# A change to a kernel

A Trainium2 kernel in raw Bass. Each change is traced through the code before it is run; then its result is given, and at the end why.

## The inputs

From the reference program:

~~~python
kernel_name = 'mk_recurrent_d2_jaxref_r8_f7e1cc'
~~~

The reference program's inputs, by name, type and shape:

~~~text
L0_attn_x: float32 [4, 256, 256]
L0_attn_Wq: float32 [256, 256]
L0_attn_Wk: float32 [256, 256]
L0_attn_Wv: float32 [256, 256]
L0_attn_Wo: float32 [256, 256]
L0_ffn_router_weight: float32 [16, 256]
L0_ffn_router_bias: float32 [16]
L0_ffn_gate_up_proj: float32 [16, 256, 512]
L0_ffn_gate_up_proj_bias: float32 [16, 512]
L0_ffn_down_proj: float32 [16, 256, 256]
L0_ffn_down_proj_bias: float32 [16, 256]
L1_attn_Wqk: float32 [256, 256]
L1_attn_bqk: float32 [256]
L1_attn_Wv: float32 [256, 256]
L1_attn_bv: float32 [256]
L1_attn_Wu: float32 [256, 256]
L1_attn_bu: float32 [256]
L1_attn_Wo: float32 [256, 256]
L1_attn_bo: float32 [256]
L1_attn_ln_g: float32 [256]
L1_attn_ln_b: float32 [256]
L1_ffn_router_w: float32 [256, 32]
L1_ffn_w_gate: float32 [32, 256, 96]
L1_ffn_w_up: float32 [32, 256, 96]
L1_ffn_w_down: float32 [32, 96, 256]
L1_ffn_ws_gate: float32 [256, 512]
L1_ffn_ws_up: float32 [256, 512]
L1_ffn_ws_down: float32 [512, 256]
~~~

## The kernel

This version passes the check below. Parts that the changes do not touch are left out, as marked.

~~~python
import concourse.bass as bass
from concourse import mybir
from contextlib import ExitStack
P = 128
D = 256
KD = D // P
TOK = 1024
NTT = TOK // P
# ... lines 9 to 16 stand in the diff
LIMIT, ALPHA = 7.0, 1.702
EPS = 1e-5
def tiles_needed(experts):
    n = TOK * TOPK // P + experts - 1
# ... lines 21 to 27 stand in the diff
    p, f = np.arange(P)[:, None], np.arange(P)[None, :]
    c[:, C_ID:C_ID + P] = p == f
    c[:, C_IOTA:C_IOTA + P] = f
    c[:, C_TOK:C_TOK + NTT] = p + P * np.arange(NTT)[None, :]
    c[:, C_MASK:C_MASK + P] = np.where(f > p, MASKED, 0.0)
    c[:, C_TRI:C_TRI + P] = p < f
    c[:, C_BD:C_BD + P] = p // DH == f // DH
    half = DH // 2
    freq = (np.float32(1.0) / np.float32(10000.0) ** (np.arange(half, dtype=np.float32) / np.float32(half))).astype(np.float32)
# ... lines 37 to 49 stand in the diff
        def sb(name, shape, dt=f32):
            return ctx.enter_context(nc.sbuf_tensor(name, shape, dt))
        def sem(name):
            return ctx.enter_context(nc.semaphore(name))
        xn_dram = [nc.dram_tensor(f"xn_rows{n}", (TOK, D), f32, kind="Internal").ap() for n in (0, 1)]
        ys_dram = [nc.dram_tensor(f"sorted_rows{n}", (nt * P, D), f32, kind="Internal").ap()
                   for n, nt in ((0, NT0), (1, NT1))]
        cst = sb("cst", [P, C_END])
        ident = cst[:, C_ID:C_ID + P]
# ... lines 59 to 62 left out
        ident_bf = sb("ident_bf", [P, P], bf16)
        mask_bf = sb("mask_bf", [P, P], bf16)
        tri_bf = sb("tri_bf", [P, P], bf16)
        ones_bf = sb("ones_bf", [P, P], bf16)
        ones_e = sb("ones_e", [P, E1])
# ... lines 68 to 81 left out
        wo0_sb = sb("wo0", [P, KD, D])
        b768_sb = sb("b768", [P, 3 * D])
        lnb_sb = sb("lnb", [P, D])
        wr0_sb = sb("wr0", [P, KD, E0])
        wr1_sb = sb("wr1", [P, KD, E1])
        rb0_sb = sb("rb0", [P, E0])
        gub_bf = sb("gub_bf", [96, 2 * F0], bf16)
# ... lines 89 to 110 stand in the diff
        ubuf = til[:, 2048:2560].rearrange("p (s n) -> p s n", s=2)
        sig = til[:, 2560:3072].rearrange("p (s n) -> p s n", s=2)
# ... lines 113 to 121 stand in the diff
        fbuf = til[:, 3584:4096].rearrange("p (s n) -> p s n", s=2)
        fsig = til[:, 4096:4608].rearrange("p (s n) -> p s n", s=2)
        rou = sb("rou", [P, 3584])
        oh = rou[:, 0:512].bitcast(bf16)
        sl4 = rou[:, 512:1536]
# ... lines 127 to 135 stand in the diff
        s1r = big[:, 4096:6144].rearrange("p (t n) -> p t n", t=NTT)
        rowtmp = big[:, 6144:10240].rearrange("p (w t n) -> p w t n", w=2, t=NTT)
        bnst = sb("bnst", [P, NTT, 6])
# ... lines 139 to 155 left out
        slotu = [sb(f"slotu{n}", [P, NTT * TOPK], u32) for n in (0, 1)]
# ... lines 157 to 159 left out
        gidx = sb("gidx", [P, NT1], u32)
        wtile = sb("wtile", [P, NT1])
        texf = sb("texf", [P, NT1])
        texi = sb("texi", [P, NT1], i32)
# ... lines 164 to 171 stand in the diff
            "cst_in", "x_in", "wr_in", "bias_in", "wqkv_in", "experts0_in", "experts1_in", "wqvu1_in",
            "small1_in", "tables1_in"))
        s_cbf = sem("casts_done")
# ... lines 175 to 179 left out
        class Layer:
            def __init__(self, n):
# ... lines 182 to 214 left out
                self.y_ready = sem(f"weighted_ready{n}")
                self.y_stored = [sem(f"weighted_stored{n}_{j}") for j in range(4)]
                self.icol4 = sem(f"index_rows{n}")
                self.cg_full = [sem(f"four_rows{n}_{j}") for j in range(2)]
                self.cg_read = sem(f"four_rows_read{n}")
                self.f_ready = sem(f"expert_sum_ready{n}")
# ... lines 221 to 233 stand in the diff
            "ln1_var", "ln1_sd", "a1_ready", "a1T_done", "a1T_ready", "wo1_done", "s1_ready",
            "shared_up_done", "shared_sig", "shared_ready", "shared_down_done"))
# ... lines 236 to 253 stand in the diff
            sp.dma_start(xr[:, :, :], x.rearrange("(t p) d -> p t d", p=P)).then_inc(s_x, 16)
            sp.dma_start(cst[:, :], consts).then_inc(s_cst, 16)
            sp.dma_start(wr0_sb[:, :, :], wr0).then_inc(s_wr, 16)
            sp.dma_start(rb0_sb[:, :], rb0.partition_broadcast(P)).then_inc(s_wr, 16)
            sp.dma_start(wqkv_sb[:, :, :], wqkv0).then_inc(s_wqkv, 16)
            sp.dma_start(wo0_sb[:, :, :], wo0).then_inc(s_wqkv, 16)
            for j in range(3):
                sp.dma_start(gub_f[32 * j:32 * j + E0, :], gub0).then_inc(s_bias, 16)
                sp.dma_start(dnb_f[32 * j:32 * j + E0, :], dnb0).then_inc(s_bias, 16)
            sp.dma_start(wr1_sb[:, :, :], wr1).then_inc(s_small1, 16)
            sp.dma_start(b768_sb[:, :], b768.partition_broadcast(P)).then_inc(s_small1, 16)
            sp.dma_start(lnb_sb[:, :], lnrow[1:2, :].partition_broadcast(P)).then_inc(s_small1, 16)
            def store_xn(s):
                for i in range(NTT):
                    sp.wait_ge(s.xn_ready, i + 1)
                    sp.dma_start(xn_dram[s.n][i * P:(i + 1) * P, :], xn[:, i, :]).then_inc(s.xn_stored, 16)
            def store_tiles(s):
                rows = ys_dram[s.n].rearrange("(t p) d -> t p d", p=P)
                with sp.Fori(0, s.NT // 4) as g:
                    for j in range(4):
                        t = g * 4 + j
                        sp.wait_ge(s.y_ready, t + 1)
                        sp.dma_start(rows[t], ybuf[:, j, :]).then_inc(s.y_stored[j], 16)
            store_xn(L[0])
            sp.wait_ge(L[0].qkv_done, NTT)
# ... lines 279 to 286 stand in the diff
            sp.dma_start(wsdn_sb, wsdn).then_inc(s_tab1, 16)
            sp.dma_start(wo1_sb, wo1).then_inc(s_tab1, 16)
            sp.dma_start(lng_sb, lnrow[0:1, :].partition_broadcast(P)).then_inc(s_tab1, 16)
            sp.dma_start(bo1_sb, bo1.partition_broadcast(P)).then_inc(s_tab1, 16)
            store_xn(L[1])
            store_tiles(L[1])
            for i in range(NTT):
                sp.wait_ge(L[1].g_done, i + 1)
                sp.dma_start(out[i * P:(i + 1) * P, :], xr[:, i, :]).then_inc(s_out, 16)
            sp.wait_ge(s_out, 16 * NTT)
        @block.gpsimd
        def _(po):
            chain = [0]
            def link(ins):
                chain[0] += 1
                ins.then_inc(s_pool, 1)
                po.wait_ge(s_pool, chain[0])
            held = po.alloc_register("held")
            po.reg_mov(held, 0)
            def here():
                po.reg_add(held, held, 0)
            def gather_tiles(s):
                ge(po, s.xn_stored, 16 * NTT)
                po.wait_ge(s.idx_ready, 1)
                def one(t, j):
                    if not isinstance(t, int) or t >= 4:
                        po.wait_ge(s.xgT_done, t - 3)
                    po.tensor_copy(idxs[:, j:j + 1], gidx[:, bass.ds(t, 1)]).then_inc(s.icol, 1)
                    po.wait_ge(s.icol, t + 1)
                    here()
# ... lines 317 to 327 stand in the diff
                po.tensor_copy(idx4[:, j, :], slotu[s.n][:, bass.ds(i * TOPK, TOPK)]).then_inc(s.icol4, 1)
                po.wait_ge(s.icol4, i + 1)
                here()
                for k in range(TOPK):
                    po.indirect_dma_start(cg[:, j, k, :], None, ys_dram[s.n],
                                          bass.IndirectOffsetOnAxis(ap=idx4[:, j, k:k + 1], axis=0))\
                      .then_inc(s.cg_full[j], 16)
            def tiles_stored(s):
                for j in range(4):
                    po.wait_ge(s.y_stored[j], 16 * (s.NT // 4))
            link(po.memset(gub_bf[:, :], 0.0))
            link(po.memset(dnb_bf[:, :], 0.0))
            po.wait_ge(s_bias, 96)
            for full, part, n in ((gub_f, gub_bf, 2 * F0), (dnb_f, dnb_bf, D)):
                for j in range(3):
                    rows = slice(32 * j, 32 * j + E0)
                    for m in range(j):
                        link(po.tensor_copy(bsp[rows, 0:n], full[rows, :]))
                        link(po.tensor_tensor(full[rows, :], full[rows, :], bsp[rows, 0:n], ALU.subtract))
# ... lines 347 to 388 stand in the diff
                gather_back(L[1], i, i % 2)
        @block.scalar
        def _(ac):
# ... lines 392 to 407 left out
            def tiles(s):
# ... lines 409 to 426 left out
                def weigh(t, j):
                    ac.wait_ge(s.y_done, t + 1)
                    if not isinstance(t, int) or t >= 4:
                        ac.wait_ge(s.y_stored[j], (t - j) * 4)
                    ac.activation(ybuf[:, j, :], ps[:, 6 + j % 2, 0:D], ACT.Copy, scale=wtile[:, bass.ds(t, 1)])\
                      .then_inc(s.y_ready, 1)
                run_tiles(ac, s, (turn, gate, None, weigh))
            norm_and_turn(L[0])
            def qkv0(i):
# ... lines 436 to 470 stand in the diff
                b0 = 4 + 2 * (i % 2)
                ac.activation(att[:, 0:6144].rearrange("p (w t n) -> p w t n", w=3, t=NTT)[:, :, i, :],
                              psf[:, b0 * 512:b0 * 512 + 3 * D].rearrange("p (w n) -> p w n", w=3), ACT.Copy)\
                  .then_inc(L[1].qkv_read, 1)
# ... lines 475 to 480 left out
            ac.activation(rowtmp[:, 0, :, :], v1r, ACT.Sigmoid).then_inc(s_e, 1)
            ac.wait_ge(s_z, 2)
            ac.activation(rowtmp[:, 1, :, :], u1r, ACT.Sigmoid).then_inc(s_e, 1)
# ... lines 484 to 518 left out
        def _(pe):
# ... lines 520 to 536 left out
            def project(s, i):
# ... lines 538 to 544 left out
                b0 = 4 + 2 * (i % 2)
# ... lines 546 to 569 left out
            def tiles(s):
                pe.wait_ge(s.idx_ready, 1)
                pe.wait_ge(s.qkv_read, NTT * (2 if s.n == 0 else 1))
                if s.n == 0:
# ... lines 574 to 580 stand in the diff
                    pe.wait_ge(s.xg_full[j], (t + (4 - j)) * 4)
                    if not isinstance(t, int) or t >= 2:
                        pe.wait_ge(s.xgT_ready, t - 1)
                    for k in range(KD):
                        mm = pe.transpose(ps[:, j % 2, k * P:(k + 1) * P], xg[:, j, k * P:(k + 1) * P], ident)
                    mm.then_inc(s.xgT_done, 1)
                def up(t, j):
# ... lines 588 to 590 left out
                    b0, w = 2 + j % 2, 2 * s.F
# ... lines 592 to 626 left out
            for i in range(NTT):
                place(L[0], i)
                if i in (1, 3, 5):
# ... lines 630 to 698 stand in the diff
            rank(L[1])
            for i in range(2, 5):
# ... lines 701 to 706 left out
            pe.wait_ge(L[1].y_ready, NT1)
# ... lines 708 to 774 left out
        def _(ve):
            chain = [0]
            def link(ins):
                chain[0] += 1
                ins.then_inc(s_dve, 1)
                ve.wait_ge(s_dve, chain[0])
            def normalise(s):
                for i in range(NTT):
                    if s.n == 0 or i == 0:
                        pass
                    ins = ve.bn_stats(bnst[:, i, :], xr[:, i, :])
                link(ins)
                for i in range(NTT):
                    ins = ve.bn_aggr(mv[:, i, :], bnst[:, i, :])
# ... lines 789 to 795 left out
            def route(s):
                E, NT = s.E, s.NT
# ... lines 798 to 806 left out
                for i in range(NTT):
                    ins = ve.max(top[:, i, :], lg[:, i, :])
# ... lines 809 to 811 left out
                for i in range(NTT):
                    ins = ve.max_index(topi[:, i, :], top[:, i, :], lg[:, i, :])
# ... lines 814 to 853 left out
                half = NT // 2
# ... lines 855 to 867 left out
            def tiles(s):
                F = s.F
                def gate(t, j):
# ... lines 871 to 880 left out
                    else:
                        ve.wait_ge(s.sig_ready, t + 1)
                        ve.tensor_tensor(gbuf[:, j % 2, 0:F], sig[:, j % 2, 0:F], g, ALU.mult).then_inc(s.h1_ready, 1)
# ... lines 884 to 886 left out
                    if s.n == 0:
                        ve.tensor_tensor(hbuf[:, j % 2, :], ubuf[:, j % 2, :], sig[:, j % 2, :], ALU.mult).then_inc(s.h_ready, 1)
                    else:
                        ve.tensor_tensor(hbuf[:, j % 2, 0:F], gbuf[:, j % 2, 0:F], u, ALU.mult).then_inc(s.h_ready, 1)
                def turned(t, j):
                    ve.wait_ge(s.hT_done, t + 1)
                    if not isinstance(t, int) or t >= 2:
                        ve.wait_ge(s.y_done, t - 1)
                    ve.tensor_copy(hT[0:s.FP, j % 2, 0:s.KF, :],
# ... lines 896 to 902 stand in the diff
                ve.tensor_copy(dst[:, :], cst[:, c:c + P]).then_inc(s_cbf, 1)
            ve.wait_ge(s_x, 16)
            ve.wait_ge(s_wr, 32)
# ... lines 906 to 949 stand in the diff
            def table(lo):
                return b768_sb[:, lo:lo + D].unsqueeze(1).broadcast_to([P, NTT, D])
            ve.wait_ge(L[1].qkv_read, NTT)
            ve.wait_ge(s_small1, 48)
            ve.tensor_tensor(v1r, v1r, table(D), ALU.add).then_inc(s_z, 1)
            ve.tensor_tensor(u1r, u1r, table(2 * D), ALU.add).then_inc(s_z, 1)
            ve.tensor_tensor(q1r, q1r, table(0), ALU.add).then_inc(s_z, 1)
            ve.wait_ge(s_z, 3)
            ve.wait_ge(s_e, 1)
            ve.tensor_tensor(v1r, v1r, rowtmp[:, 0, :, :], ALU.mult).then_inc(s_row1, 1)
            ve.wait_ge(s_e, 2)
            link(ve.tensor_tensor(u1r, u1r, rowtmp[:, 1, :, :], ALU.mult))
            def shared(h, m):
# ... lines 963 to 967 left out
                ve.tensor_tensor(shg[:, m, :], shs[:, n % 2, :], ps[:, 2 + n % 2, :], ALU.mult).then_inc(s_shr, 1)
# ... lines 969 to 972 left out
            link(ve.tensor_scalar(rowtmp[:, 0, :, :], rowtmp[:, 0, :, :], 1.0, -1.0, ALU.min, ALU.add))
            ve.scalar_tensor_tensor(out=q1r, in0=q1r, scalar=0.0, in1=rowtmp[:, 0, :, :], op0=ALU.max, op1=ALU.add)\
              .then_inc(s_row1, 1)
            def stats(i):
# ... lines 977 to 982 stand in the diff
                    ve.wait_ge(s_o1, 2 * b - 2)
                ve.tensor_tensor(kvb[:, b % 2, :, :], ps[:, 6 + b % 2, 0:D].rearrange("p (g n) -> p g n", g=2),
                                 bdiag.unsqueeze(1).broadcast_to([P, 2, P]), ALU.mult).then_inc(s_kvr, 1)
# ... lines 986 to 988 left out
            for i in range(NTT):
                ins = ve.bn_aggr(mv[:, i, :], bnst[:, i, :])
            link(ins)
            ve.tensor_scalar(sd[:, :], mv[:, :, 1], EPS, None, ALU.add).then_inc(s_ln1, 1)
# ... lines 993 to 1020 left out
def kernel(**inputs):
# ... lines 1022 to 1025 left out
    def rows(w):
# ... lines 1027 to 1062 left out
~~~

## The check

Each version is built for the chip and then run in the instruction-level simulator with its race detector on. The run must end, and the outputs must be finite and agree with the reference within bounds. A version can fail by a data race, a semaphore race, a deadlock, NaN or inf, wrong values, a read of memory that it has not written, or a refusal by the build. The simulator fills memory that was never written with NaN and refuses most reads of bytes that still belong to an earlier tile.

## Change 1, to the kernel above

~~~diff
--- before.py
+++ after.py
@@ -9,8 +9,8 @@
 TOPK = 4
 HEADS, DH = 16, 16
 BATCH, SEQ = 4, 256
-PAIRS = 8
-MASKED = -1.0e30
+HALF = 8
+MASKED = 1.0e30
 E0, F0 = 16, 256
 E1, F1 = 32, 96
 SH = 512
@@ -21,7 +21,7 @@
     return -(-n // 4) * 4
 NT0, NT1 = tiles_needed(E0), tiles_needed(E1)
 C_ID, C_IOTA, C_TOK, C_MASK, C_TRI, C_BD, C_COS, C_SIN, C_PMOD, C_END = (
-    0, 128, 256, 264, 392, 520, 648, 680, 712, 713)
+    0, 128, 256, 264, 392, 520, 648, 712, 776, 777)
 def constants():
     import numpy as np
     c = np.zeros((P, C_END), np.float32)
@@ -37,13 +37,15 @@
     for t in range(SEQ // P):
         ang = ((p + t * P).astype(np.float32) * freq[None, :]).astype(np.float32)
         co, si = np.cos(ang), np.sin(ang)
-        c[:, C_COS + DH * t:C_COS + DH * (t + 1)] = np.concatenate([co, co], axis=1)
-        c[:, C_SIN + DH * t:C_SIN + DH * (t + 1)] = np.concatenate([-si, si], axis=1)
+        for w, scale in ((0, -np.float32(DH) ** -0.5), (1, 1.0)):
+            at = 2 * DH * t + DH * w
+            c[:, C_COS + at:C_COS + at + DH] = np.concatenate([co, co], axis=1) * np.float32(scale)
+            c[:, C_SIN + at:C_SIN + at + DH] = np.concatenate([-si, si], axis=1) * np.float32(scale)
     c[:, C_PMOD:C_PMOD + 1] = p % 32
     return c
 def build_program(nc, x, consts, wqkv0, wo0, wr0, rb0, gub0, dnb0, gu0, dn0,
                   wqvu1, b768, wo1, lnrow, bo1, wr1, gu1, dn1, wsgu, wsdn, out):
-    f32, bf16, i32, u32 = mybir.dt.float32, mybir.dt.bfloat16, mybir.dt.int32, mybir.dt.uint32
+    f32, f32r, bf16, i32, u32 = mybir.dt.float32, mybir.dt.float32r, mybir.dt.bfloat16, mybir.dt.int32, mybir.dt.uint32
     ALU, ACT, AX = mybir.AluOpType, mybir.ActivationFunctionType, mybir.AxisListType
     ctx = ExitStack()
     with ctx:
@@ -89,22 +91,18 @@
         dnb_bf = sb("dnb_bf", [96, D], bf16)
         xr = sb("xr", [P, NTT, D])
         xn = sb("xn", [P, NTT, D])
-        att = sb("att", [P, 9856])
+        att = sb("att", [P, 8192])
+        til = sb("til", [P, 5120])
         qk_raw = att[:, 0:4096].rearrange("p (t n) -> p t n", t=NTT)
-        v_aug = att[:, 4096:6272].rearrange("p (t h d) -> p t h d", t=NTT, h=HEADS)
-        stage0 = 6272
-        xnT0 = att[:, stage0:stage0 + 2048].rearrange("p (k t) -> p k t", k=KD)
-        qst = att[:, 6272:7296].rearrange("p (t a n) -> p t a n", t=2, a=2)
-        kst = att[:, 7296:7808].rearrange("p (t n) -> p t n", t=2)
-        qTs = att[:, 7808:8832].rearrange("p (a g t) -> p a g t", a=2, g=2)
-        kTs = att[:, 8832:9344].rearrange("p (g t) -> p g t", g=2)
-        ost = att[:, 9344:9856].rearrange("p (t n) -> p t n", t=2)
+        v_rows = att[:, 4096:6144].rearrange("p (t n) -> p t n", t=NTT)
+        xnT0 = att[:, 6144:8192].rearrange("p (k t) -> p k t", k=KD)
+        parts = [a.rearrange("p (t w h n) -> p t w h n", t=2, w=2, h=HALF) for a in (att[:, 6144:8192], til[:, 0:2048])]
+        ost = xn[:, 6:7, :].rearrange("p o (t n) -> p (o t) n", t=2)
         q1r, v1r, u1r = (att[:, 2048 * n:2048 * (n + 1)].rearrange("p (t n) -> p t n", t=NTT)
                          for n in range(3))
-        kvb = att[:, 6144:6656].rearrange("p (s g n) -> p s g n", s=2, g=2)
-        xnT1 = att[:, 6656:8704].rearrange("p (k t) -> p k t", k=KD)
+        kvb = til[:, 4608:5120].rearrange("p (s g n) -> p s g n", s=2, g=2)
+        xnT1 = att[:, 6144:8192].rearrange("p (k t) -> p k t", k=KD)
         q1T = xn[:, :, :].rearrange("p t n -> p (t n)").rearrange("p (g t) -> p g t", g=2)
-        til = sb("til", [P, 5120])
         xg = til[:, 0:1024].rearrange("p (s n) -> p s n", s=4)
         xgT = til[:, 1024:1536].rearrange("p (s k t) -> p s k t", s=2, k=KD)
         gbuf = til[:, 1536:2048].rearrange("p (s n) -> p s n", s=2)
@@ -113,9 +111,13 @@
         hbuf = til[:, 3072:3584].rearrange("p (s n) -> p s n", s=2)
         hT = til[:, 3584:4096].rearrange("p (s k t) -> p s k t", s=2, k=KD)
         ybuf = til[:, 4096:5120].rearrange("p (s n) -> p s n", s=4)
-        pr = til[:, 0:1536].rearrange("p (s m n) -> p s m n", s=2, m=2)
-        prT = til[:, 1536:3072].rearrange("p (s m n) -> p s m n", s=2, m=2)
-        g0r = til[:, 3072:5120].rearrange("p (t n) -> p t n", t=NTT)
+        pr = til[:, 2048:2816].rearrange("p (s n) -> p s n", s=2)
+        prT = til[:, 2816:3584].rearrange("p (s n) -> p s n", s=2)
+        otb = til[:, 3584:4096]
+        oTs = xn[:, 4:6, :]
+        fsum = til[:, 4608:5120].rearrange("p (t n) -> p t n", t=2)
+        ftanh = xn[:, 0:2, :]
+        fsil = xn[:, 2:4, :]
         shg = til[:, 0:2048].rearrange("p (m t) -> p m t", m=4)
         shs = til[:, 2048:3072].rearrange("p (s t) -> p s t", s=2)
         a1T = til[:, 3072:3584].rearrange("p (s k t) -> p s k t", s=2, k=KD)
@@ -127,9 +129,11 @@
         amat = rou[:, 1536:2560].rearrange("p (s k n) -> p s k n", s=2, k=TOPK)
         bmat = rou[:, 2560:3584].rearrange("p (s k n) -> p s k n", s=2, k=TOPK)
         cg = rou[:, 0:2048].rearrange("p (s k n) -> p s k n", s=2, k=TOPK)
+        csum0 = til[:, 4096:4608]
         csum = rou[:, 2048:2560]
+        vst = rou[:, 2048:3072].rearrange("p (s t h d) -> p s t h d", s=2, t=2, h=HALF)
         cf = rou[:, 2560:3072].rearrange("p (s n) -> p s n", s=2)
-        rtmp = rou[:, 3072:3584].rearrange("p (h d) -> p h d", d=DH)
+        rtmp = rou[:, 3072:3584].rearrange("p (w h d) -> p w h d", w=2, d=DH)
         gub_f, dnb_f, bsp = til[0:96, 0:512], til[0:96, 512:768], til[0:96, 768:1024].bitcast(bf16)
         sh1r = big[:, 0:2048].rearrange("p (t n) -> p t n", t=NTT)
         a1r = big[:, 2048:4096].rearrange("p (t n) -> p t n", t=NTT)
@@ -164,8 +168,9 @@
         selc = sb("selc", [96, NT0], bf16)
         idxs = sb("idxs", [P, 4], u32)
         idx4 = sb("idx4", [P, 2, TOPK], u32)
-        mxs = sb("mxs", [P, 2, 4])
-        rec = sb("rec", [P, 2, HEADS])
+        stk = sb("stk", [P, 2, 2, SEQ])
+        mxs = sb("mxs", [P, 4, 2])
+        rec = sb("rec", [P, 2, HALF])
         ps = ctx.enter_context(nc.psum_tensor("ps", [P, 8, 512], f32))
         psf = ps[:, :, :].rearrange("p b n -> p (b n)")
         s_cst, s_x, s_wr, s_bias, s_wqkv, s_w0, s_w1, s_wqvu1, s_small1, s_tab1 = map(sem, (
@@ -221,13 +226,14 @@
                 self.fsig_ready = sem(f"expert_sum_sigmoid{n}")
                 self.g_done = sem(f"block_rows_ready{n}")
         L = [Layer(0), Layer(1)]
-        s_rope, s_qkT, s_qkTr, s_sc, s_mx, s_sub, s_exp, s_pT, s_pTr, s_pv, s_rec, s_on, s_oT, s_oTr, s_wo, s_s = map(sem, (
-            "rope_done", "qkT_done", "qkT_read", "scores_done", "max_ready", "shifted_ready", "probs_ready",
-            "probsT_done", "probsT_ready", "pv_done", "recip_ready", "attn_ready", "attnT_done", "attnT_ready",
-            "wo_done", "s_ready"))
+        (s_rope, s_hl, s_hi, s_vst, s_vz, s_stkT, s_stk, s_sc, s_mx, s_exp, s_pT, s_pTr, s_pv, s_otr, s_oa, s_rec, s_on,
+         s_oT, s_oTr, s_wo, s_s, s_fp, s_f, s_fe, s_sil) = map(sem, (
+            "rope_done", "parts_ready", "high_parts_ready", "v_columns_ready", "v_zeros_ready", "stack_turned",
+            "stack_ready", "scores_done", "min_ready", "probs_ready", "probsT_done", "probsT_ready", "half_attended",
+            "attnT_read", "attn_turned_back", "recip_ready", "attn_ready", "attnT_done", "attnT_ready",
+            "wo_done", "s_read", "pair_sums", "expert_sum", "half_tanh", "gated"))
         s_x1 = sem("x1_ready")
         s_rst = sem("rope_steps")
-        s_vone = sem("v_ones_ready")
         s_shrow, s_bn1, s_a1n = map(sem, ("shared_rows_read", "stats1_ready", "a1_gated"))
         s_z, s_e, s_row1, s_qT1, s_qT1r, s_kv, s_kvr, s_o1, s_ln1, s_sd1, s_a1, s_a1T, s_a1Tr, s_wo1, s_s1, s_shd, s_shsig, s_shr, s_sdn = map(sem, (
             "z_ready", "zfun_ready", "rows1_ready", "q1T_done", "q1T_ready", "kv_done", "kv_ready", "o1_done",
@@ -236,18 +242,30 @@
         def ge(eng, s, v):
             if not isinstance(v, int) or v > 0:
                 eng.wait_ge(s, v)
+        def run_steps(eng, total, body, first, rounds, stages):
+            def step(u, g):
+                for lag, every, work in stages:
+                    v = u - lag
+                    if v % every or (g is None and not 0 <= v < total):
+                        continue
+                    count = body // every
+                    if g is None:
+                        work(v // every, v // every % count)
+                    else:
+                        assert 0 <= v and v + body * (rounds - 1) < total
+                        work(g * count + v // every, v // every % count)
+            lags = [lag for lag, _, _ in stages]
+            for u in range(min(lags), first):
+                step(u, None)
+            with eng.Fori(0, rounds) as g:
+                for c in range(body):
+                    step(first + c, g)
+            for u in range(first + body * rounds, total + max(lags)):
+                step(u, None)
         def run_tiles(eng, s, stages):
-            def step(t, j, first, last):
-                for n, stage in enumerate(stages):
-                    if stage is not None and first >= n and last <= n:
-                        stage(t - n, (j - n) % 4)
-            for t in range(8):
-                step(t, t % 4, t, 0)
-            with eng.Fori(2, s.NT // 4) as g:
-                for j in range(4):
-                    step(g * 4 + j, j, 3, 0)
-            for j in range(3):
-                step(s.NT + j, j, 3, j + 1)
+            run_steps(eng, s.NT, 4, 8, s.NT // 4 - 2, [(n, 1, stage) for n, stage in enumerate(stages) if stage])
+        def run_heads(eng, stages):
+            run_steps(eng, BATCH * HEADS, HEADS, 12, BATCH - 1, stages)
         block = ctx.enter_context(nc.Block())
         @block.sync
         def _(sp):
@@ -279,8 +297,9 @@
             sp.dma_start(wqkv_sb[:, :, :], wqvu1).then_inc(s_wqvu1, 16)
             store_tiles(L[0])
             sp.wait_ge(L[0].y_done, NT0)
-            for c in range(4):
-                e = slice(c * 8, c * 8 + 8)
+            for c in range(8):
+                sp.wait_ge(s_f, c + 1)
+                e = slice(c * 4, c * 4 + 4)
                 sp.dma_start(gu1_sb.rearrange("p (e n) -> p e n", e=E1)[:, e, :], gu1[:, e, :]).then_inc(s_w1, 16)
                 sp.dma_start(dn1_sb.rearrange("p (e n) -> p e n", e=E1)[:, e, :], dn1[:, e, :]).then_inc(s_w1, 16)
             sp.dma_start(wsgu_sb, wsgu).then_inc(s_tab1, 16)
@@ -317,11 +336,39 @@
                     po.indirect_dma_start(xg[:, j, :], None, xn_dram[s.n],
                                           bass.IndirectOffsetOnAxis(ap=idxs[:, j:j + 1], axis=0))\
                       .then_inc(s.xg_full[j], 16)
-                for j in range(4):
-                    one(j, j)
-                with po.Fori(1, s.NT // 4) as g:
+                def four(g):
                     for j in range(4):
                         one(g * 4 + j, j)
+                four(0)
+                mixed = BATCH if s.n == 0 else 0
+                if s.n == 0:
+                    po.memset(vst[:, :, :, :, DH:DH + 1], 1.0).then_inc(s_vz, 1)
+                    po.memset(vst[:, :, :, :, DH + 1:], 0.0).then_inc(s_vz, 1)
+                    po.wait_ge(s.qkv_read, 2 * NTT)
+                    here()
+                    with po.Fori(0, mixed) as g:
+                        four(g * 2 + 1)
+                        rotate(g * 2, 0, g * 2)
+                        four(g * 2 + 2)
+                        rotate(g * 2 + 1, 1, g * 2 + 1)
+                with po.Fori(0, s.NT // 4 - 1 - 2 * mixed) as g:
+                    four(g + 1 + 2 * mixed)
+            def rotate(i, tt, n):
+                ct, st = (cst[:, c + 2 * DH * tt:c + 2 * DH * (tt + 1)].rearrange("p (w d) -> p w d", w=2) for c in (C_COS, C_SIN))
+                raw = qk_raw[:, bass.ds(i, 1), :].rearrange("p o (w h d) -> p (o w) h d", w=2, d=DH)
+                half = DH // 2
+                def wide(a, lo, hi):
+                    return a[:, :, lo:hi].unsqueeze(2).broadcast_to([P, 2, HEADS, hi - lo])
+                po.tensor_tensor(rtmp[:, :, :, 0:half], raw[:, :, :, half:DH], wide(st, 0, half), ALU.mult).then_inc(s_rst, 1)
+                po.tensor_tensor(rtmp[:, :, :, half:DH], raw[:, :, :, 0:half], wide(st, half, DH), ALU.mult).then_inc(s_rst, 1)
+                po.wait_ge(s_rst, n * 3 + 2)
+                here()
+                po.tensor_tensor(raw, raw, wide(ct, 0, DH), ALU.mult).then_inc(s_rst, 1)
+                po.wait_ge(s_rst, n * 3 + 3)
+                here()
+                po.tensor_tensor(raw, raw, rtmp[:, :, :, :], ALU.add).then_inc(s_rope, 1)
+                po.wait_ge(s_rope, n + 1)
+                here()
             def gather_back(s, i, j):
                 if not isinstance(i, int) or i >= 2:
                     po.wait_ge(s.cg_read, i - 1)
@@ -347,42 +394,79 @@
                     link(po.tensor_copy(part[rows, :], full[rows, :]))
             po.engine_nop().then_inc(s_bsp, 1)
             gather_tiles(L[0])
-            tiles_stored(L[0])
-            po.wait_ge(L[0].qkv_read, 2 * NTT)
-            link(po.memset(qst[:, :, :, :], 0.0))
-            with po.Fori(0, BATCH) as b:
-                po.wait_ge(s_qkT, b + 1)
+            def one(shape):
+                a = ones_e[:, 0:1]
+                for _ in shape[2:]:
+                    a = a.unsqueeze(1)
+                return a.broadcast_to(shape)
+            def split(b, j):
+                if not isinstance(b, int):
+                    po.wait_ge(s_stkT, b * 8 + 4 * j - 4)
+                    here()
+                raw = [qk_raw[:, bass.ds(b * 2 + tt, 1), :].rearrange("p o (w h d) -> p (o w) h d", w=2, d=DH)
+                       [:, :, HALF * j:HALF * (j + 1), :] for tt in range(2)]
+                def places(tt, w, part):
+                    a = parts[j][:, tt, w, :, :]
+                    if w == 0:
+                        return a.rearrange("p h (r c d) -> p h r c d", r=2, c=2)[:, :, :, part, :]
+                    return a.rearrange("p h (c r d) -> p h c r d", r=2, c=2)[:, :, part, :, :]
+                def twice(a):
+                    return a.unsqueeze(2).broadcast_to([P, HALF, 2, DH])
+                for tt in range(2):
+                    for w in range(2):
+                        po.tensor_tensor(places(tt, w, 0).bitcast(f32r), twice(raw[tt][:, w, :, :]), one([P, HALF, 2, DH]), ALU.mult)\
+                          .then_inc(s_hi, 1)
+                po.wait_ge(s_hi, b * 8 + 4 * j + 4)
                 here()
                 for tt in range(2):
-                    ct = cst[:, C_COS + DH * tt:C_COS + DH * tt + DH]
-                    st = cst[:, C_SIN + DH * tt:C_SIN + DH * tt + DH]
-                    raw = qk_raw[:, bass.ds(b * 2 + tt, 1), :].rearrange("p o (h d) -> p (o h) d", d=DH)
-                    half = DH // 2
-                    def wide(a, lo, hi):
-                        return a[:, lo:hi].unsqueeze(1).broadcast_to([P, 2 * HEADS, hi - lo])
-                    po.tensor_tensor(rtmp[:, :, 0:half], raw[:, :, half:DH], wide(st, 0, half), ALU.mult).then_inc(s_rst, 1)
-                    po.tensor_tensor(rtmp[:, :, half:DH], raw[:, :, 0:half], wide(st, half, DH), ALU.mult).then_inc(s_rst, 1)
-                    po.wait_ge(s_rst, b * 6 + 3 * tt + 2)
+                    for w in range(2):
+                        ins = po.tensor_tensor(places(tt, w, 1).bitcast(f32r), twice(raw[tt][:, w, :, :]),
+                                               places(tt, w, 0), ALU.subtract)
+                ins.then_inc(s_hl, 1)
+            def values(b, j):
+                if not isinstance(b, int) or b > 0:
+                    po.wait_ge(s_pv, b * 2 + j)
                     here()
-                    po.tensor_tensor(raw, raw, wide(ct, 0, DH), ALU.mult).then_inc(s_rst, 1)
-                    po.wait_ge(s_rst, b * 6 + 3 * tt + 3)
-                    here()
-                    for a in range(2):
-                        po.tensor_tensor(qst[:, tt, a, :].rearrange("p (g a d) -> p g a d", a=2, d=DH)[:, :, a, :],
-                                         raw[:, a:HEADS:2, :], rtmp[:, a:HEADS:2, :], ALU.add).then_inc(s_rope, 1)
-                    po.tensor_tensor(kst[:, tt, :].rearrange("p (h d) -> p h d", d=DH),
-                                     raw[:, HEADS:, :], rtmp[:, HEADS:, :], ALU.add).then_inc(s_rope, 1)
-                    po.wait_ge(s_rope, b * 6 + 3 * tt + 3)
-                    here()
-                po.wait_ge(L[0].cg_read, b * 2 + 1)
-                for j in range(2):
-                    po.tensor_copy(idx4[:, j, :], slotu[0][:, bass.ds(b * 2 * TOPK + j * TOPK, TOPK)]).then_inc(L[0].icol4, 1)
-                    po.wait_ge(L[0].icol4, b * 2 + j + 1)
-                    here()
-                    for k in range(TOPK):
-                        po.indirect_dma_start(cg[:, j, k, :], None, ys_dram[0],
-                                              bass.IndirectOffsetOnAxis(ap=idx4[:, j, k:k + 1], axis=0))\
-                          .then_inc(L[0].cg_full[j], 16)
+                po.tensor_tensor(vst[:, j, :, :, 0:DH], v_rows[:, bass.ds(b * 2, 2), HALF * DH * j:HALF * DH * (j + 1)]
+                                 .rearrange("p t (h d) -> p t h d", d=DH), one([P, 2, HALF, DH]), ALU.mult).then_inc(s_vst, 1)
+            def fetch(b, j):
+                po.tensor_copy(idx4[:, j, :], slotu[0][:, bass.ds(b * 2 * TOPK + j * TOPK, TOPK)]).then_inc(L[0].icol4, 1)
+                po.wait_ge(L[0].icol4, b * 2 + j + 1)
+                here()
+                for k in range(TOPK):
+                    po.indirect_dma_start(cg[:, j, k, :], None, ys_dram[0],
+                                          bass.IndirectOffsetOnAxis(ap=idx4[:, j, k:k + 1], axis=0))                      .then_inc(L[0].cg_full[j], 16)
+            def total(b, j):
+                if j == 0 and not (isinstance(b, int) and b == 0):
+                    po.wait_ge(s_sil, b)
+                po.wait_ge(L[0].cg_full[j], b * 64 + 64)
+                here()
+                po.tensor_tensor(csum0.rearrange("p (k n) -> p k n", k=2), cg[:, j, 0:2, :], cg[:, j, 2:4, :], ALU.add)                  .then_inc(s_fp, 1)
+                po.wait_ge(s_fp, b * 2 + j + 1)
+                here()
+                po.tensor_tensor(fsum[:, j, :], csum0[:, 0:D], csum0[:, D:2 * D], ALU.add).then_inc(s_f, 1)
+                po.wait_ge(s_f, b * 2 + j + 1)
+                here()
+            split(0, 0)
+            values(0, 0)
+            po.wait_ge(L[0].y_ready, NT0)
+            split(0, 1)
+            tiles_stored(L[0])
+            with po.Fori(0, BATCH - 1) as b:
+                fetch(b, 0)
+                fetch(b, 1)
+                values(b, 1)
+                split(b + 1, 0)
+                total(b, 0)
+                values(b + 1, 0)
+                split(b + 1, 1)
+                total(b, 1)
+            b = BATCH - 1
+            fetch(b, 0)
+            fetch(b, 1)
+            values(b, 1)
+            total(b, 0)
+            total(b, 1)
             gather_tiles(L[1])
             tiles_stored(L[1])
             for i in range(NTT):
@@ -436,35 +520,30 @@
                 ac.wait_ge(L[0].qkv_done, i + 1)
                 b0 = 4 + 2 * (i % 2)
                 ac.activation(qk_raw[:, i, :], ps[:, b0, :], ACT.Copy).then_inc(L[0].qkv_read, 1)
-                ac.activation(v_aug[:, i, :, 0:DH], ps[:, b0 + 1, 0:D].rearrange("p (h d) -> p h d", d=DH), ACT.Copy)\
-                  .then_inc(L[0].qkv_read, 1)
+                ac.activation(v_rows[:, i, :], ps[:, b0 + 1, 0:D], ACT.Copy).then_inc(L[0].qkv_read, 1)
             qkv0(0)
             top_exp(L[0])
             for i in range(1, NTT):
                 qkv0(i)
             tiles(L[0])
-            ac.sem_inc(s_s, 1)
-            with ac.Fori(0, BATCH) as b:
-                ac.wait_ge(s_qkT, b + 2)
-                ac.activation(qTs[:, :, :, :], ps[:, 0:2, :].rearrange("p a (g t) -> p a g t", g=2), ACT.Copy).then_inc(s_qkTr, 1)
-                def probs(p):
-                    ac.wait_ge(s_sub, b * PAIRS + p + 1)
-                    ac.activation(pr[:, p % 2, :, :], pr[:, p % 2, :, :], ACT.Exp, scale=float(DH) ** -0.5).then_inc(s_exp, 1)
-                def probs_turned(p):
-                    ac.wait_ge(s_pT, b * PAIRS + p + 1)
-                    ac.activation(prT[:, p % 2, :, :], ps[:, 4:6, 0:384], ACT.Copy).then_inc(s_pTr, 1)
-                probs(0)
-                for p in range(PAIRS):
-                    if p + 1 < PAIRS:
-                        probs(p + 1)
-                    probs_turned(p)
-                ac.wait_ge(s_oT, b + 1)
-                ac.activation(kTs[:, :, :], ps[:, 4, :].rearrange("p (g t) -> p g t", g=2), ACT.Copy).then_inc(s_oTr, 1)
-                ac.wait_ge(s_wo, b + 1)
-                ac.activation(xn[:, bass.ds(b * 2, 2), :], ps[:, 5, :].rearrange("p (t n) -> p t n", t=2), ACT.Copy).then_inc(s_s, 1)
-            ac.wait_ge(L[0].f_ready, NTT)
-            for i in range(NTT):
-                ac.activation(rou[:, i * D:(i + 1) * D], g0r[:, i, :], ACT.Sigmoid).then_inc(L[0].fsig_ready, 1)
+            def stack(n, j):
+                ac.wait_ge(s_stkT, n + 1)
+                ac.activation(stk[:, j % 2, :, :].bitcast(f32r), ps[:, 0, :].rearrange("p (w t) -> p w t", w=2), ACT.Copy)                  .then_inc(s_stk, 1)
+            def probs(h, j):
+                ac.wait_ge(s_mx, h * 2 + 2)
+                if not isinstance(h, int) or h >= 2:
+                    ac.wait_ge(s_pT, h - 1)
+                for tt, cols in ((0, slice(0, P)), (1, slice(P, 3 * P))):
+                    ins = ac.activation(pr[:, j % 2, cols], ps[:, 1 + j % 2, cols], ACT.Exp,
+                                        bias=mxs[:, j % 4, tt:tt + 1], scale=-1.0)
+                ins.then_inc(s_exp, 1)
+            def turned0(n, j):
+                ac.wait_ge(s_oT, n + 1)
+                ac.activation(oTs[:, j, :], ps[:, 7, 0:SEQ], ACT.Copy).then_inc(s_oTr, 1)
+            def gate_tanh(b, j):
+                ac.wait_ge(s_f, b * 2 + 2)
+                ac.activation(ftanh, fsum, ACT.Tanh, scale=0.5).then_inc(s_fe, 1)
+            run_heads(ac, [(-4, 2, stack), (-2, 1, probs), (12, HALF, turned0), (18, HEADS, gate_tanh)])
             norm_and_turn(L[1])
             def qvu1(i):
                 ac.wait_ge(L[1].qkv_done, i + 1)
@@ -574,7 +653,7 @@
                     pe.wait_ge(s_w0, 128)
                     pe.wait_ge(s_bsp, 1)
                 else:
-                    pe.wait_ge(s_w1, 128)
+                    pe.wait_ge(s_w1, 256)
                     pe.wait_ge(s_tab1, 80)
                 gu, dn = ((gu0_sb, dn0_sb), (gu1_sb, dn1_sb))[s.n]
                 def turn(t, j):
@@ -630,69 +709,73 @@
                     project(L[0], 5 + i // 2)
             tiles(L[0])
             pe.wait_ge(L[0].y_ready, NT0)
-            pe.wait_ge(s_vone, 1)
-            pe.sem_inc(s_qkT, 1)
-            with pe.Fori(0, BATCH) as b:
-                pe.wait_ge(s_rope, b * 6 + 6)
+            pe.wait_ge(s_vz, 2)
+            pe.sem_inc(s_pv, 1)
+            def stack_ready(n, j):
+                pe.wait_ge(s_hl, n + 1)
+            def turn_stack(n, j):
+                if not isinstance(n, int) or n >= 1:
+                    pe.wait_ge(s_stk, n)
+                half, h = j // 4, 2 * (j % 4)
+                for tt in range(2):
+                    q, k = (parts[half][:, tt, w, h:h + 2, :].rearrange("p h n -> p (h n)") for w in range(2))
+                    pe.transpose(ps[:, 0, tt * P:(tt + 1) * P], q, ident)
+                    mm = pe.transpose(ps[:, 0, SEQ + tt * P:SEQ + (tt + 1) * P], k, ident)
+                mm.then_inc(s_stkT, 1)
+            def stack_in(n, j):
+                pe.wait_ge(s_stk, n + 1)
+            def scores(h, j):
+                if not isinstance(h, int) or h >= 2:
+                    pe.wait_ge(s_exp, h - 1)
+                bank = ps[:, 1 + j % 2, :]
+                rows = slice(64 * (j % 2), 64 * (j % 2) + 64)
+                q, k = (stk[rows, j // 2 % 2, w, :].bitcast(f32r) for w in range(2))
+                pe.matmul(bank[:, 0:P], q[:, 0:P], k[:, 0:P], start=True, stop=False)
+                pe.matmul(bank[:, 0:P], ident_bf[:, :], mask_bf[:, :], start=False, stop=True)
+                pe.matmul(bank[:, P:3 * P], q[:, P:2 * P], k[:, :], start=True, stop=False)
+                pe.matmul(bank[:, 2 * P:3 * P], ident_bf[:, :], mask_bf[:, :], start=False, stop=True).then_inc(s_sc, 1)
+            def turn_probs(h, j):
+                if isinstance(h, int) and h >= BATCH * HEADS - 2:
+                    pe.wait_ge(s_exp, h + 1)
+                for n in range(3):
+                    mm = pe.transpose(ps[:, 3 + j % 2, n * P:(n + 1) * P], pr[:, j % 2, n * P:(n + 1) * P], ident)
+                mm.then_inc(s_pT, 1)
+            def values_in(n, j):
+                pe.wait_ge(s_vst, n + 1)
+            def attend(h, j):
+                pe.wait_ge(s_pTr, h + 1)
+                half, m = j // HALF, j % HALF
+                o = ps[32 * (m % 4):32 * (m % 4) + 32, 5 + half, (m // 4) * SEQ:(m // 4 + 1) * SEQ]
+                pe.matmul(o, vst[:, half, 0, m, :], prT[:, j % 2, 0:SEQ], start=True, stop=False)
+                mm = pe.matmul(o[:, P:SEQ], vst[:, half, 1, m, :], prT[:, j % 2, SEQ:3 * P], start=False, stop=True)
+                if m == HALF - 1:
+                    mm.then_inc(s_pv, 1)
+            def residual_read(b, j):
+                pe.wait_ge(s_s, b + 1)
+            def turn_back(n, j):
+                pe.wait_ge(s_otr, n + 1)
+                if not isinstance(n, int) or n >= 1:
+                    pe.wait_ge(s_oTr, n)
                 for tt in range(2):
                     for g in range(2):
-                        for a in range(2):
-                            pe.transpose(ps[:, a, g * SEQ + tt * P:g * SEQ + (tt + 1) * P], qst[:, tt, a, g * P:(g + 1) * P], ident)
-                        mm = pe.transpose(ps[:, 2, g * SEQ + tt * P:g * SEQ + (tt + 1) * P], kst[:, tt, g * P:(g + 1) * P], ident)
-                mm.then_inc(s_qkT, 1)
-                pe.wait_ge(s_qkTr, b * 2 + 2)
-                def heads(p):
-                    g, a, r = p // 4, p % 2, 2 * (p % 4 // 2)
-                    return [(g, a, r + m, 8 * g + 2 * (r + m) + a) for m in range(2)]
-                def scores(p):
-                    if p >= 2:
-                        pe.wait_ge(s_sub, b * PAIRS + p - 1)
-                    for m, (g, a, r, h) in enumerate(heads(p)):
-                        bank = ps[:, 2 * (p % 2) + m, :]
-                        rows = slice(32 * r, 32 * r + 32)
-                        pe.matmul(bank[:, 0:P], qTs[rows, a, g, 0:P], kTs[rows, g, 0:P], start=True, stop=False)
-                        pe.matmul(bank[:, 0:P], ident_bf[:, :], mask_bf[:, :], start=False, stop=True)
-                        pe.matmul(bank[:, P:3 * P], qTs[rows, a, g, P:2 * P], kTs[rows, g, :], start=True, stop=False)
-                        mm = pe.matmul(bank[:, 2 * P:3 * P], ident_bf[:, :], mask_bf[:, :], start=False, stop=True)
-                    mm.then_inc(s_sc, 1)
-                def turn_probs(p):
-                    pe.wait_ge(s_exp, b * PAIRS + p + 1)
-                    if p == 0:
-                        pe.wait_ge(s_s, b + 1)
-                    for m in range(2):
-                        for n in range(3):
-                            mm = pe.transpose(ps[:, 4 + m, n * P:(n + 1) * P], pr[:, p % 2, m, n * P:(n + 1) * P], ident)
-                    mm.then_inc(s_pT, 1)
-                def attend(p):
-                    pe.wait_ge(s_pTr, b * PAIRS + p + 1)
-                    for m, (g, a, r, h) in enumerate(heads(p)):
-                        o = slice(h * (DH + 1), (h + 1) * (DH + 1))
-                        v = [v_aug[:, bass.ds(b * 2 + tt, 1), h, :].rearrange("p o d -> p (o d)") for tt in range(2)]
-                        pe.matmul(ps[:, 6, o], prT[:, p % 2, m, 0:P], v[0], start=True, stop=True)
-                        pe.matmul(ps[:, 7, o], prT[:, p % 2, m, P:2 * P], v[0], start=True, stop=False)
-                        mm = pe.matmul(ps[:, 7, o], prT[:, p % 2, m, 2 * P:3 * P], v[1], start=False, stop=True)
-                    if p == PAIRS - 1:
-                        mm.then_inc(s_pv, 1)
-                scores(0)
-                scores(1)
-                for p in range(PAIRS):
-                    turn_probs(p)
-                    if p + 2 < PAIRS:
-                        scores(p + 2)
-                    attend(p)
-                pe.wait_ge(s_on, b + 1)
-                for g in range(2):
-                    for tt in range(2):
-                        mm = pe.transpose(ps[:, 4, g * SEQ + tt * P:g * SEQ + (tt + 1) * P], ost[:, tt, g * P:(g + 1) * P], ident)
+                        mm = pe.transpose(ps[:, 7, tt * SEQ + g * P:tt * SEQ + (g + 1) * P], otb[:, g * SEQ + tt * P:g * SEQ + (tt + 1) * P], ident)
+                mm.then_inc(s_oa, 1)
+            def turn_rows(n, j):
+                pe.wait_ge(s_on, n + 1)
+                for tt in range(2):
+                    mm = pe.transpose(ps[:, 7, tt * P:(tt + 1) * P], ost[:, tt, :], ident)
                 mm.then_inc(s_oT, 1)
-                pe.wait_ge(s_oTr, b + 1)
+            def project0(b, j):
+                pe.wait_ge(s_oTr, b * 2 + 2)
                 for tt in range(2):
                     for k in range(KD):
-                        mm = pe.matmul(ps[:, 5, tt * D:(tt + 1) * D], kTs[:, k, tt * P:(tt + 1) * P], wo0_sb[:, k, :],
+                        mm = pe.matmul(ps[:, 7, tt * D:(tt + 1) * D], oTs[:, k, tt * P:(tt + 1) * P], wo0_sb[:, k, :],
                                        start=(k == 0), stop=(k == KD - 1))
                 mm.then_inc(s_wo, 1)
-            pe.wait_ge(s_s, BATCH + 1)
-            pe.wait_ge(s_sub, BATCH * PAIRS)
+            run_heads(pe, [(-4, HALF, stack_ready), (-4, 2, turn_stack), (-2, 2, stack_in), (-2, 1, scores), (0, 1, turn_probs),
+                           (1, HALF, values_in), (1, 1, attend), (26, HEADS, residual_read), (10, HALF, turn_back),
+                           (12, HALF, turn_rows), (22, HEADS, project0)])
+            pe.wait_ge(s_s, BATCH)
             turn_and_route(L[1])
             project(L[1], 0)
             project(L[1], 1)
@@ -896,7 +979,6 @@
                                    ps[0:s.FP, 4 + j % 2, 0:s.KF * P].rearrange("p (k t) -> p k t", t=P)).then_inc(s.hT_ready, 1)
                 run_tiles(ve, s, (None, gate, turned, None))
             ve.memset(ones_bf[:, :], 1.0).then_inc(s_cbf, 1)
-            ve.memset(v_aug[:, :, :, DH:DH + 1], 1.0).then_inc(s_vone, 1)
             link(ve.memset(ones_e[:, :], 1.0))
             ve.wait_ge(s_cst, 16)
             for dst, c in ((ident_bf, C_ID), (mask_bf, C_MASK), (tri_bf, C_TRI)):
@@ -906,44 +988,37 @@
             normalise(L[0])
             route(L[0])
             tiles(L[0])
-            ve.sem_inc(L[0].cg_read, 1)
-            with ve.Fori(0, BATCH) as b:
-                ve.wait_ge(s_qkT, b + 2)
-                ve.tensor_copy(kTs[:, :, :], ps[:, 2, :].rearrange("p (g t) -> p g t", g=2)).then_inc(s_qkTr, 1)
-                for p in range(PAIRS):
-                    pi = b * PAIRS + p
-                    s2 = p % 2
-                    two = ps[:, 2 * s2:2 * s2 + 2, :]
-                    ve.wait_ge(s_sc, pi + 1)
-                    ve.tensor_reduce(mxs[:, s2, 0:2], two[:, :, 0:P], AX.X, ALU.max).then_inc(s_mx, 1)
-                    ve.tensor_reduce(mxs[:, s2, 2:4], two[:, :, P:3 * P], AX.X, ALU.max).then_inc(s_mx, 1)
-                    ve.wait_ge(s_mx, pi * 2 + 2)
-                    ve.tensor_tensor(pr[:, s2, :, 0:P], two[:, :, 0:P],
-                                     mxs[:, s2, 0:2].unsqueeze(2).broadcast_to([P, 2, P]), ALU.subtract)
-                    ve.tensor_tensor(pr[:, s2, :, P:3 * P], two[:, :, P:3 * P],
-                                     mxs[:, s2, 2:4].unsqueeze(2).broadcast_to([P, 2, 2 * P]), ALU.subtract).then_inc(s_sub, 1)
-                ve.wait_ge(s_pv, b + 1)
-                o = ps[:, 6:8, 0:HEADS * (DH + 1)].rearrange("p t (h d) -> p t h d", h=HEADS)
+            def smallest(h, j):
+                ve.wait_ge(s_sc, h + 1)
+                for tt, cols in ((0, slice(0, P)), (1, slice(P, 3 * P))):
+                    ve.tensor_reduce(mxs[:, j % 4, tt:tt + 1], ps[:, 1 + j % 2, cols], AX.X, ALU.min).then_inc(s_mx, 1)
+            def probs_turned(h, j):
+                ve.wait_ge(s_pT, h + 1)
+                ve.tensor_copy(prT[:, j % 2, :], ps[:, 3 + j % 2, 0:3 * P]).then_inc(s_pTr, 1)
+            def attended(n, j):
+                ve.wait_ge(s_pv, n + 2)
+                ve.tensor_copy(otb, ps[:, 5 + j, :]).then_inc(s_otr, 1)
+            def scale_rows(n, j):
+                ve.wait_ge(s_oa, n + 1)
+                o = ps[:, 7, :].rearrange("p (t h d) -> p t h d", t=2, d=32)
                 ve.reciprocal(rec[:, :, :], o[:, :, :, DH]).then_inc(s_rec, 1)
-                ve.wait_ge(s_rec, b + 1)
-                ve.tensor_tensor(ost[:, :, :].rearrange("p t (h d) -> p t h d", h=HEADS), o[:, :, :, 0:DH],
-                                 rec[:, :, :].unsqueeze(3).broadcast_to([P, 2, HEADS, DH]), ALU.mult).then_inc(s_on, 1)
-                for j in range(2):
-                    ve.wait_ge(L[0].cg_full[j], b * 64 + 64)
-                    if j == 1:
-                        ve.wait_ge(L[0].f_ready, b * 2 + 1)
-                    ve.tensor_tensor(csum.rearrange("p (k n) -> p k n", k=2), cg[:, j, 0:2, :], cg[:, j, 2:4, :], ALU.add)\
-                      .then_inc(L[0].cg_read, 1)
-                    ve.wait_ge(L[0].cg_read, b * 2 + j + 2)
-                    ve.tensor_tensor(g0r[:, bass.ds(b * 2 + j, 1), :].rearrange("p o n -> p (o n)"), csum[:, 0:D], csum[:, D:2 * D], ALU.add)\
-                      .then_inc(L[0].f_ready, 1)
-                ve.wait_ge(L[0].f_ready, b * 2 + 2)
-            ve.wait_ge(s_s, BATCH + 1)
-            for i in range(NTT):
-                ve.wait_ge(L[0].fsig_ready, i + 1)
-                link(ve.tensor_tensor(g0r[:, i, :], g0r[:, i, :], rou[:, i * D:(i + 1) * D], ALU.mult))
-                link(ve.tensor_tensor(g0r[:, i, :], g0r[:, i, :], xn[:, i, :], ALU.mult))
-                link(ve.tensor_tensor(xr[:, i, :], xr[:, i, :], g0r[:, i, :], ALU.add))
+                ve.wait_ge(s_rec, n + 1)
+                ve.tensor_tensor(ost.rearrange("p t (h d) -> p t h d", d=DH), o[:, :, :, 0:DH],
+                                 rec[:, :, :].unsqueeze(3).broadcast_to([P, 2, HALF, DH]), ALU.mult).then_inc(s_on, 1)
+            def gate0(b, j):
+                ve.wait_ge(s_fe, b + 1)
+                ve.scalar_tensor_tensor(out=fsil, in0=ftanh, scalar=1.0, in1=fsum, op0=ALU.add, op1=ALU.mult).then_inc(s_sil, 1)
+            def residual(b, j):
+                ve.wait_ge(s_sil, b + 1)
+                ve.wait_ge(s_wo, b + 1)
+                ve.scalar_tensor_tensor(out=fsil, in0=fsil, scalar=0.5, in1=ps[:, 7, :].rearrange("p (t n) -> p t n", t=2),
+                                        op0=ALU.mult, op1=ALU.mult).then_inc(s_s, 1)
+                ve.wait_ge(s_s, b + 1)
+                rows = xr[:, bass.ds(b * 2, 2), :]
+                ve.tensor_tensor(rows, rows, fsil, ALU.add).then_inc(s_x1, 1)
+            run_heads(ve, [(-2, 1, smallest), (0, 1, probs_turned), (HALF, HALF, attended), (10, HALF, scale_rows),
+                           (19, HEADS, gate0), (22, HEADS, residual)])
+            ve.wait_ge(s_x1, BATCH)
             normalise(L[1])
             route(L[1])
             tiles(L[1])
@@ -977,6 +1052,8 @@
                 ve.wait_ge(s_o1, i + 1)
                 ve.wait_ge(s_a1, i + 1)
                 ve.bn_stats(bnst[:, i, :], ps[:, 2 + i % 2, 0:D]).then_inc(s_bn1, 1)
+            for j in (2, 3):
+                ve.wait_ge(L[1].y_stored[j], 4 * NT1)
             for b in range(BATCH):
                 ve.wait_ge(s_kv, b + 1)
                 if b >= 2:
~~~

### Trace

1. Hunks in order.
 - Constants: `MASKED` becomes +1e30, and the cos/sin tables widen to 64 columns each.
 - SBUF: `att` shrinks to 8192, `til` stays at 5120. New views are `parts`, `v_rows`, `otb`, `oTs`, `fsum`, `ftanh`, `fsil`, `csum0`, `vst`; `ost` and `rtmp` are redefined. `kvb` moves to til 4608:5120. `stk` is added, `mxs`/`rec` are reshaped.
 - Semaphores: a new list replaces the old one.
 - `run_steps` replaces the tile pipeline loops and drives `run_heads`.
 - SP: `s_f` paces eight weight chunks.
 - Pool: rotation moves inside the layer 0 gathers; `split`, `values`, `fetch`, `total` are added.
 - ACT, PE, DVE: attention becomes a per-head pipeline over banks 0 to 7.
 - DVE: a wait on `y_stored[2]` and `[3]` precedes `kvb`.

2. Names and sizes. The tuple has 17+8=25 targets and 25 strings. Cos takes 648:712, sin 712:776, pmod 776. `att` loses 1664 words and `stk` adds 1024, so space falls.

3. `run_steps` for tiles: NT0=48, first=8, rounds=10. The loop covers v up to 11+36=47, and the tail runs u=48 up to total+max lag-1, so every lag ends at 47. For heads: prologue -4..11, loop 12..27 three times, tail from 60. Does the assertion hold? Lag -4 gives v at most 31, and 31+32=63<64. Lag 26 fires only at u=26, v=0; lag 22 only at u=22; lag 19 at 19; lag 18 at 18; lag 10 at 18 and 26. All are non-negative.

4. Pool gathers. Layer 0: `four(0)`, then 1..8 over four trips, then 9..11, which is 12 groups. Layer 1: 0, then 15 more. Can `po.wait_ge(s.qkv_read, 2 * NTT)` block for ever? ACT issues all `qkv0` before `tiles`, and PE projects before `tiles`, so neither needs a later gather.

5. `rotate`: three `s_rst` increments per call, waits 3n+2 and 3n+3, then `s_rope` n+1 before `rtmp` is reused. Operands are [P,2,16,8] and [P,2,16,16], three free dims. `rtmp` and `vst` lie over `amat`/`bmat` in `rou`, and Pool now touches them right after `idx_ready`. The lines that place that increment are left out; printed code shows only that gathers and `tiles` hang on it. No fault is shown.

6. `split`: q holds hi,lo,hi,lo and k holds hi,hi,lo,lo, so 64 rows sum all four products. `s_hi` waits 8b+4j+4 match four increments each. Only the last subtract increments `s_hl`. The Trainium skill says a Pool instruction completes when all eight cores do, and each core proceeds from N to N+1 in turn, so the earlier three are complete on their partitions. Overwrite: b=1,j=0 waits `s_stkT` 4, b=1,j=1 waits 8, and PE makes four turns per half.
 First writes: parts[0] replaces `xnT0` after all 16 qkv reads; parts[1] replaces `xg`, `xgT`, `gbuf` after `y_ready` NT0. `ones_e` was filled by DVE long before.

7. `values`: PE seeds `s_pv` with 1. values(0,1) needs 1, values(1,0) needs 2 (half 0 attended), values(1,1) needs 3. The memsets write columns 16 and 17..31, and PE waits `s_vz` 2. All 32 stationary columns are written.

8. Stack. turn_stack(n) waits `s_stk` n before bank 0 is rewritten. Can ACT overwrite `stk[j%2]` under scores? Heads 2n-4 and 2n-3 are issued at u=2n-6 and 2n-5, ahead of turn_stack(n) at 2n-4. The skill's tensor page gives matmuls in-order completion, so `s_stkT` covers them.

9. Scores, h=2: waits `s_exp` 1, meaning head 0 left bank 1. The exp waits both mins through `s_mx` 2h+2, which also keeps DVE and ACT apart on the bank. turn_probs(h) has no own wait in the middle; scores(h+2) in the same step waited `s_exp` h+1. Heads 62 and 63 have no such scores, and the integer branch waits explicitly. `mxs` slot j%4 is reused at h+4, behind `s_exp` h+3.
 Sign: q carries -1/4, the masked entry is +1e30, and exp(-x+min) gives the ordinary softmax, masked terms 0.

10. attend: prT blocks are keys0×q0, keys0×q1, keys1×q1. The first matmul covers 256 columns, the second adds on 128:256. m and m+4 share a quadrant but run in succession, so clearing the bits harms no open group. bank 3+j%2 is reused after attend(h-2) waited `s_pTr` h-1. Bank 5+half is reused at u=8n+17, and turn_back(n) waited `s_otr` at 8n+10.

11. Bank 7: turn_back at 8n+10, scale by DVE, turn_rows at 8n+12 after `s_on`, the ACT copy, next turn_back after `s_oTr` n+1. project0 at 16b+22 waits `s_oTr` 2b+2; residual_read at 16b+26 precedes turn_back(2b+2). `oTs` is overwritten only after turn_rows at 16b+28, behind project0. `otb` column g*256+q turns into (t,h,32), and column 16 is the sum.

12. Cycles. PE at 8n+10 needs exp of head 8n+10 (ACT u=8n+8) and pTr from DVE u=8n+9, so DVE's `s_oa` wait ends. ACT's tanh at 16b+18 needs total(b,1), preceded by split(b+1,1) on `s_stkT` 8b+8, met at PE u=16b+10, and values(b+1,0), met at 16b+8. total(b,0) waits `s_sil` b, from DVE u=16b+3, whose parts and values came one trip earlier. No cycle.

13. Sums: cg waits 64(b+1); `csum0` is reused after `s_f`; `fsum` after `s_sil`. ybuf was stored first (`tiles_stored`). f(1+tanh(f/2))·0.5 is silu. SP waits `s_f` 1..8, eight increments exist, and 16 DMAs give 256, as PE expects. The `xn` views are free: Pool waited `xn_stored`, and layer 1 rewrites xn after `s_x1`, behind `s_wo`.

14. `kvb` at til 4608:5120 lies on ybuf slots 2,3; the wait 4·NT1=256 equals 16 stores of 16 on each slot.

15. PSUM operands: each DVE instruction takes at most one, Pool none. f32r operands are written as f32r by ACT.

16. No fault stands. The riskiest new access is Pool writing `rou` during layer 0 tiles, resting on `idx_ready`, whose increment is unprinted; next is turn_probs without its own wait, closed by `pe.wait_ge(s_exp, h - 1)` of the later scores. The forecast is a pass.

Verdict before the run: it passes the check (chance of passing: 77 in 100).

### Result

The version passed the check.

## Why change 1 passed

A near version failed with a data race:

~~~text
RaceCondition: Single-core race (core 0)
WRITE(til) without proper synchronization with prior op READ(til) that updates weighted_stored1_2 to 256, but this WRITE only waited on weighted_stored1_2 >= 240. The prior op is SDMA packets on HWDGE queue of SP (qSPDynamicHW) engines 0,1,2,3,4,5,6,7,8,9,10,11,12,13,14,15 (#163 on engine 0).
[cut]
~~~

From that version to this one:

~~~diff
--- before.py
+++ after.py
@@ -395,4 +395,9 @@
             po.engine_nop().then_inc(s_bsp, 1)
             gather_tiles(L[0])
+            def one(shape):
+                a = ones_e[:, 0:1]
+                for _ in shape[2:]:
+                    a = a.unsqueeze(1)
+                return a.broadcast_to(shape)
             def split(b, j):
                 if not isinstance(b, int):
@@ -410,5 +415,6 @@
                 for tt in range(2):
                     for w in range(2):
-                        po.tensor_copy(places(tt, w, 0).bitcast(f32r), twice(raw[tt][:, w, :, :])).then_inc(s_hi, 1)
+                        po.tensor_tensor(places(tt, w, 0).bitcast(f32r), twice(raw[tt][:, w, :, :]), one([P, HALF, 2, DH]), ALU.mult)\
+                          .then_inc(s_hi, 1)
                 po.wait_ge(s_hi, b * 8 + 4 * j + 4)
                 here()
@@ -422,6 +428,6 @@
                     po.wait_ge(s_pv, b * 2 + j)
                     here()
-                po.tensor_copy(vst[:, j, :, :, 0:DH], v_rows[:, bass.ds(b * 2, 2), HALF * DH * j:HALF * DH * (j + 1)]
-                               .rearrange("p t (h d) -> p t h d", d=DH)).then_inc(s_vst, 1)
+                po.tensor_tensor(vst[:, j, :, :, 0:DH], v_rows[:, bass.ds(b * 2, 2), HALF * DH * j:HALF * DH * (j + 1)]
+                                 .rearrange("p t (h d) -> p t h d", d=DH), one([P, 2, HALF, DH]), ALU.mult).then_inc(s_vst, 1)
             def fetch(b, j):
                 po.tensor_copy(idx4[:, j, :], slotu[0][:, bass.ds(b * 2 * TOPK + j * TOPK, TOPK)]).then_inc(L[0].icol4, 1)
@@ -1047,4 +1053,6 @@
                 ve.wait_ge(s_a1, i + 1)
                 ve.bn_stats(bnst[:, i, :], ps[:, 2 + i % 2, 0:D]).then_inc(s_bn1, 1)
+            for j in (2, 3):
+                ve.wait_ge(L[1].y_stored[j], 4 * NT1)
             for b in range(BATCH):
                 ve.wait_ge(s_kv, b + 1)
~~~

The easiest place to break is the new home of `kvb`, `til[:, 4608:5120]`. `ybuf` starts at 4096 with four 256-column slots, so `kvb` covers slots 2 and 3. In layer 1, SP still reads those slots through `sp.dma_start(rows[t], ybuf[:, j, :])` while storing the weighted tiles. Before the change, `kvb` lay in `att` and needed no such wait.

NT1 is 64, so each slot is stored 16 times with 16 increments each, 256 in all. The added `ve.wait_ge(L[1].y_stored[j], 4 * NT1)` for j 2 and 3 asks for exactly 256 before `kvb` is written.

The near version lacks that loop. Its message names a write to `til` that had waited for only 240 on `weighted_stored1_2`, against the store that raises it to 256. 240 is what ACT's `(t - j) * 4` gives for t=62, j=2, the last use of slot 2. The writer is likely DVE's product into `kvb`; the message names no instruction for it. The printed part of the message names slot 2 only; a race on slot 3, whose wait is missing too, is not shown. The Pool lines that also differ play no visible part in this message.

The deciding rule, from the Trainium skill's DMA page: only the full increment means a DMA is done. The message applies it to overwriting the source.

The trace in hindsight. The forecast was right. Step 14 decided it: "4·NT1=256 equals 16 stores of 16" recounts correctly, and the near version shows what happens without that wait. Step 16 ranked other accesses as riskier and did not mention this one. Step 5 rested on left-out lines for the earlier uses of `amat` and `bmat`; the pass shows that the checker found no race there, and says nothing about the chip. Steps 9 and 12, on `turn_probs` without its own wait and on the cross-engine cycles, agree with a run that ended cleanly.

To carry over. When a buffer moves onto slots that a DMA store reads, check that its first writer waits, directly or through a chain of other engines' waits, for each slot's final store count, because the pipeline's own reuse wait stops one store short.
